# A change to a kernel

A Trainium2 kernel in Tile for eight cores. Each change is traced through the code before it is run; then its result is given, and at the end why.

## The inputs

From the reference program:

~~~python
kernel_name = 'mk_prb_d1_jaxref_r8_9a3f7e'
_drawn_inputs = setup_float32
def setup_float32(seed: int=0):
    np.random.seed(seed)
    _w = jnp.asarray
    def _L0_attn_setup():
        import jax, jax.numpy as jnp
        import numpy as np
        B, S, E, H = (4, 256, 128, 16)
        D = E // H
        def _split_heads(x):
            b, s, _ = x.shape
            return x.reshape(b, s, H, D).transpose(0, 2, 1, 3)
        key = jax.random.key(0)
        ks = jax.random.split(key, 6)
        scale = 1.0 / np.sqrt(E)
        return {'inputs': jax.random.normal(ks[0], (B, S, E), dtype=jnp.float32), 'Wq': jax.random.normal(ks[1], (E, E), dtype=jnp.float32) * scale, 'bq': jnp.zeros((E,), dtype=jnp.float32), 'Wk': jax.random.normal(ks[2], (E, E), dtype=jnp.float32) * scale, 'bk': jnp.zeros((E,), dtype=jnp.float32), 'Wv': jax.random.normal(ks[3], (E, E), dtype=jnp.float32) * scale, 'bv': jnp.zeros((E,), dtype=jnp.float32), 'Wo': jax.random.normal(ks[4], (E, E), dtype=jnp.float32) * scale, 'bo': jnp.zeros((E,), dtype=jnp.float32)}
    _L0_attn_in = _L0_attn_setup()
    def _L0_ffn_setup():
        import jax, jax.numpy as jnp
        import numpy as np
        TOP_K = 2
        key = jax.random.key(0)
        k0, k1, k2, k3, k4 = jax.random.split(key, 5)
        B, S, D, H, E = (4, 256, 128, 256, 8)
        x = jax.random.normal(k0, (B, S, D), dtype=jnp.float32)
        router_w = jax.random.normal(k1, (E, D), dtype=jnp.float32) * D ** (-0.5)
        w_gate = jax.random.normal(k2, (E, D, H), dtype=jnp.float32) * D ** (-0.5)
        w_up = jax.random.normal(k3, (E, D, H), dtype=jnp.float32) * D ** (-0.5)
        w_down = jax.random.normal(k4, (E, H, D), dtype=jnp.float32) * H ** (-0.5)
        return {'x': x, 'router_w': router_w, 'w_gate': w_gate, 'w_up': w_up, 'w_down': w_down}
    _L0_ffn_in = _L0_ffn_setup()
    _d = {'L0_attn_inputs': _L0_attn_in['inputs'], 'L0_attn_Wq': _L0_attn_in['Wq'], 'L0_attn_bq': _L0_attn_in['bq'], 'L0_attn_Wk': _L0_attn_in['Wk'], 'L0_attn_bk': _L0_attn_in['bk'], 'L0_attn_Wv': _L0_attn_in['Wv'], 'L0_attn_bv': _L0_attn_in['bv'], 'L0_attn_Wo': _L0_attn_in['Wo'], 'L0_attn_bo': _L0_attn_in['bo'], 'L0_ffn_router_w': _L0_ffn_in['router_w'], 'L0_ffn_w_gate': _L0_ffn_in['w_gate'], 'L0_ffn_w_up': _L0_ffn_in['w_up'], 'L0_ffn_w_down': _L0_ffn_in['w_down']}
    _x0 = _d['L0_attn_inputs']
    _d['L0_attn_inputs'] = jax.random.normal(jax.random.fold_in(jax.random.key(0), 1), (4, 1024, 128), dtype=_x0.dtype)
    del _x0
    return _d
def setup_float32(seed=0):
    import zlib
    import numpy as np
    out = dict(_drawn_inputs(seed))
    spreads = {'L0_attn_bq': (0.0, 0.8),
     'L0_attn_bk': (0.0, 0.8),
     'L0_attn_bv': (0.0, 0.1),
     'L0_attn_bo': (0.0, 0.1)}
    factors = {}
    for name, (base, spread) in spreads.items():
        noise = np.random.default_rng([zlib.crc32(name.encode()), seed]).standard_normal(out[name].shape)
        drawn = base * np.exp(spread * noise) if base else spread * noise
        out[name] = jnp.asarray(drawn.astype(out[name].dtype))
    for name, factor in factors.items():
        out[name] = (out[name] * factor).astype(out[name].dtype)
    return out
def setup_inputs():
    return {k: jnp.asarray(v).astype(jnp.bfloat16) for k, v in setup_float32(0).items()}
~~~

## The kernel

This version passes the check below.

~~~python
import concourse.bass as bass
from concourse import mybir
from concourse.libnrt import (
    PhysicalAddress,
    get_dma_mask_from_physical,
    logical_to_physical_core_id,
)
F32 = mybir.dt.float32
BF16 = mybir.dt.bfloat16
I32 = mybir.dt.int32
ALU = mybir.AluOpType
ACT = mybir.ActivationFunctionType
AX = mybir.AxisListType
SAFE_SCORE = 70.0
def input_shard_spec():
    return {"L0_attn_inputs": (("core_a", "core_b"), "hbm", None)}
def _constants(nc, cp):
    ident = cp.tile([128, 128], BF16, name="ident")
    nc.gpsimd.memset(ident[:], 1.0)
    nc.gpsimd.affine_select(
        out=ident[:], in_=ident[:], compare_op=ALU.is_equal, fill=0.0,
        base=0, pattern=[[-1, 128]], channel_multiplier=1,
    )
    scr = cp.tile([128, 2], F32, name="scr")
    nc.gpsimd.memset(scr[:], 1e-5)
    vext = cp.tile([128, 8, 16, 9], BF16, name="vext")
    nc.gpsimd.memset(vext[:, :, :, 8:9], 1.0)
    recv = cp.tile([128, 8, 512], BF16, name="recv")
    nc.gpsimd.memset(recv[:, 1:8].bitcast(F32), 0.0)
    xnTo = cp.tile([128, 512], BF16, name="xnTo")
    return ident, scr, vext, recv, xnTo
def kernel(tc, ins, outs):
    nc = tc.nc
    out = outs[0]
    x_in = ins["L0_attn_inputs"]
    Wq, Wk, Wv, Wo = (ins["L0_attn_" + n] for n in ("Wq", "Wk", "Wv", "Wo"))
    bq, bk, bv, bo = (ins["L0_attn_" + n] for n in ("bq", "bk", "bv", "bo"))
    rw, wg, wu, wd = (ins["L0_ffn_" + n] for n in ("router_w", "w_gate", "w_up", "w_down"))
    PE, DVE, POOL, SP, ACTE = (
        mybir.EngineType.PE,
        mybir.EngineType.DVE,
        mybir.EngineType.Pool,
        mybir.EngineType.SP,
        mybir.EngineType.Activation,
    )
    INV = 1.0 / (8.0**0.5)
    with (
        tc.sbuf_pool(name="const", bufs=1) as cp,
        tc.sbuf_pool(name="pp", bufs=3) as ppool,
        tc.sbuf_pool(name="hp", bufs=3) as hpool,
        tc.psum_pool(name="ps", bufs=1) as ps,
        tc.psum_pool(name="pw", bufs=1) as pw,
        tc.psum_pool(name="po", bufs=1) as po,
        tc.manual_schedule(),
        tc.collective(
            replica_groups=[list(range(8))],
            shared_outs=[(consts := _constants(nc, cp))[3][:], consts[4][:]], sems=4,
        ) as cc,
    ):
        ident, scr, vext, recv, xnTo = consts
        xs = cp.tile([128, 4, 128], BF16, name="xs")
        x_rows = x_in[0].rearrange("(p j) d -> p j d", j=4)
        nc.sync.dma_start(out=xs[:, 0:2], in_=x_rows[:, 0:2])
        nc.sync.dma_start(out=xs[:, 2:4], in_=x_rows[:, 2:4])
        wqk = cp.tile([128, 2, 128], BF16, name="wqk")
        wg_sb = cp.tile([128, 8, 256], BF16, name="wg_sb")
        nc.sync.dma_start(out=wg_sb[:, 0:4], in_=wg[0:4].rearrange("e d h -> d e h"))
        nc.sync.dma_start(out=wqk[:, 1], in_=Wk[:, :])
        nc.sync.dma_start(out=wqk[:, 0], in_=Wq[:, :])
        bqk = cp.tile([128, 2], BF16, name="bqk")
        nc.sync.dma_start(out=bqk[:, 0:1], in_=bq[:].unsqueeze(1))
        nc.sync.dma_start(out=bqk[:, 1:2], in_=bk[:].unsqueeze(1))
        rw_sb = cp.tile([8, 128], BF16, name="rw_sb")
        nc.sync.dma_start(out=rw_sb[:], in_=rw[:, :])
        nc.sync.dma_start(out=wg_sb[:, 4:8], in_=wg[4:8].rearrange("e d h -> d e h"))
        wvo = cp.tile([128, 2, 128], BF16, name="wvo")
        nc.sync.dma_start(out=wvo[:, 0], in_=Wv[:, :])
        bvo_bc = cp.tile([128, 2, 128], BF16, name="bvo_bc")
        nc.sync.dma_start(out=bvo_bc[:, 0], in_=bv[:].unsqueeze(0).to_broadcast([128, 128]))
        wu_sb = cp.tile([128, 8, 256], BF16, name="wu_sb")
        nc.sync.dma_start(out=bvo_bc[:, 1], in_=bo[:].unsqueeze(0).to_broadcast([128, 128]))
        wd_sb = cp.tile([128, 8, 2, 128], BF16, name="wd_sb")
        ones = cp.tile([128, 512], BF16, name="ones")
        nc.vector.memset(ones[:], 1.0)
        bcol = cp.tile([128, 2], F32, name="bcol")
        nc.scalar.activation(scr[:, 0:1], scr[:, 1:2], ACT.Sqrt)
        idv = ident[:].rearrange("p (g s d) -> p s g d", g=2, s=8)
        km = cp.tile([128, 8], F32, name="km")
        nc.vector.tensor_reduce(out=km[:], in_=idv, axis=AX.XY, op=ALU.add)
        kone = cp.tile([128, 9], F32, name="kone")
        nc.vector.tensor_reduce(out=kone[:, 0:8], in_=idv[:, :, :, 0], axis=AX.X, op=ALU.add)
        nc.vector.tensor_copy(out=kone[:, 8:9], in_=kone[:, 0:1])
        qm = cp.tile([128, 8], F32, name="qm")
        nc.vector.tensor_scalar(
            out=qm[:], in0=kone[:, 1:9], scalar1=-1.0, scalar2=1.0, op0=ALU.mult, op1=ALU.add
        )
        blk = cp.tile([128, 16], F32, name="blk")
        nc.vector.tensor_reduce(
            out=blk[:], in_=ident[:].rearrange("p (h d) -> p h d", d=8), axis=AX.X, op=ALU.add
        )
        warm = ps.tile([128, 2, 512], F32, name="warm", offset=8192)
        for i in range(54):
            nc.tensor.matmul(warm[:, i % 2, 0:64], lhsT=ones[:, 0:128], rhs=ones[:, 0:64], start=True, stop=True)
        stats = cp.tile([128, 4, 6], F32, name="stats")
        mv = cp.tile([128, 4, 2], F32, name="mv")
        rstd = cp.tile([128, 4], F32, name="rstd")
        std = cp.tile([128, 4], F32, name="std")
        xn = cp.tile([128, 4, 128], BF16, name="xn")
        xnTm = cp.tile([128, 512], BF16, name="xnTm")
        xnT = (xnTm, xnTo)
        def ln_stats(a, b):
            for j in range(a, b):
                nc.vector.bn_stats(out=stats[:, j], in_=xs[:, j])
            for j in range(a, b):
                nc.vector.bn_aggr(out=mv[:, j], in_=stats[:, j])
            nc.scalar.activation(std[:, a:b], mv[:, a:b, 1], ACT.Sqrt, bias=scr[:, 1:2])
        def ln_apply(j):
            nc.vector.tensor_scalar(
                out=xn[:, j], in0=xs[:, j], scalar1=mv[:, j, 0:1], scalar2=rstd[:, j : j + 1],
                op0=ALU.subtract, op1=ALU.mult,
            )
        qc = cp.tile([128, 512], BF16, name="qc")
        kc = cp.tile([128, 2, 512], BF16, name="kc")
        qT = cp.tile([128, 8, 512], BF16, name="qT")
        kT = cp.tile([128, 8, 2, 512], BF16, name="kT")
        tg = cp.tile([128, 16, 512], F32, name="tg")
        def xtrans(js, pool, tag):
            tp = pool.tile([128, len(js), 128], BF16, name="tp", tag=tag)
            for i, j in enumerate(js):
                nc.tensor.transpose(tp[:, i], xn[:, j], ident[:])
            return tp
        def proj(i, h, pool, tag):
            w = pool.tile([128, 512], F32, name="w", tag=tag)
            nc.tensor.matmul(w[:], lhsT=wqk[:, i], rhs=xnT[h][:], start=True, stop=True)
            return w
        def wgate(c):
            return wg_sb[:, c // 2, (c % 2) * 128 : (c % 2 + 1) * 128]
        def gate_tanh(c0, nc_, t0, nt, r):
            gp = ps.tile([128, nc_, nt], F32, name="gp", offset=4096 * r)
            for c in range(c0, c0 + nc_):
                nc.tensor.matmul(
                    gp[:, c - c0], lhsT=wgate(c), rhs=xnTm[:, t0 : t0 + nt], start=True, stop=True,
                )
            nc.scalar.activation(tg[:, c0 : c0 + nc_, t0 : t0 + nt], gp[:], ACT.Tanh, scale=0.5)
        def kset(s, h):
            nc.gpsimd.tensor_scalar(
                out=kT[:, s, h], in0=kc[:, h], scalar1=km[:, s : s + 1], scalar2=kone[:, s + 1 : s + 2],
                op0=ALU.mult, op1=ALU.add,
            )
        def qset(s):
            nc.gpsimd.tensor_scalar(
                out=qT[:, s], in0=qc[:], scalar1=qm[:, s : s + 1], scalar2=0.0, op0=ALU.mult, op1=ALU.add
            )
        def bias(dst, w, i, a):
            nc.vector.tensor_scalar(
                out=dst, in0=w[:], scalar1=bcol[:, i : i + 1], scalar2=0.0, op0=ALU.add, op1=ALU.max,
                accum_out=am[:, 0, a : a + 1],
            )
        def lowest(src, a):
            nc.vector.tensor_scalar(
                out=junk[:], in0=src, scalar1=-1.0, scalar2=0.0, op0=ALU.mult, op1=ALU.max,
                accum_out=am[:, 1, a : a + 1],
            )
        def arms():
            for arm in tc.SwitchCoreId([POOL], n=128):
                base = arm.logical - arm.logical % 8
                yield arm, arm.logical % 8, [
                    logical_to_physical_core_id(base + k, arm.node_id_4) % 128 for k in range(8)
                ]
        def swap():
            for arm, r, phys in arms():
                to = PhysicalAddress.from_phys(phys[r ^ 1], node_id=arm.node_id_4)
                cc.remote_dma(
                    xnTo[:], xnTm[:], remote_sem=cc.sems[3], pid=to.pnc, routing_id=to.rid,
                    dma_engine_mask=get_dma_mask_from_physical(phys[r], phys[r ^ 1]),
                )
                cc.wait_entry_barrier(synchronizes=[recv[:], xnTo[:]])
                cc.wait_inc(
                    cc.sems[3], get_dma_mask_from_physical(phys[r ^ 1], phys[r]).bit_count(), acquire=[xnTo[:]]
                )
        def flat(t):
            return t[:].rearrange("p j t -> p (j t)")
        xmT = cp.tile([128, 4, 128], BF16, name="xmT")
        rwT = cp.tile([128, 8], BF16, name="rwT")
        lgc = cp.tile([128, 5, 8], F32, name="lgc")
        lg = cp.tile([128, 4, 8], F32, name="lg")
        mw = cp.tile([128, 4, 8], F32, name="mw")
        mx8 = cp.tile([128, 4, 8], F32, name="mx8")
        rep = cp.tile([128, 4, 8], F32, name="rep")
        sel = cp.tile([128, 4, 8], F32, name="sel")
        th = cp.tile([128, 4, 8], F32, name="th")
        gs = cp.tile([128, 4], F32, name="gs")
        gate = cp.tile([128, 4, 8], BF16, name="gate")
        am = cp.tile([128, 3, 3], F32, name="am")
        junk = cp.tile([128, 512], BF16, name="junk")
        pr = cp.tile([128, 1], F32, name="pr")
        bmax = cp.tile([1, 1], F32, name="bmax")
        okf = cp.tile([1, 1], I32, name="okf")
        def match(j):
            nc.vector.match_replace(out=rep[:, j], in_to_replace=mx8[:, j], in_values=lg[:, j], imm_value=-3.0e38)
        ln_stats(0, 2)
        ln_stats(2, 4)
        nc.gpsimd.tensor_copy(out=bcol[:], in_=bqk[:])
        nc.scalar.activation(scr[:, 0:1], scr[:, 1:2], ACT.Exp)
        nc.vector.reciprocal(rstd[:, 0:2], std[:, 0:2])
        ln_apply(0)
        ln_apply(1)
        nc.vector.reciprocal(rstd[:, 2:4], std[:, 2:4])
        tr = ps.tile([128, 4, 128], BF16, name="tr", offset=0)
        for j in range(4):
            nc.tensor.transpose(tr[:, j], xs[:, j], ident[:])
        ta = xtrans((0, 1), pw, "w")
        ln_apply(2)
        nc.vector.tensor_copy(out=xnTm[:, 0:256], in_=flat(ta))
        ln_apply(3)
        gate_tanh(0, 4, 0, 256, 1)
        tb = xtrans((2, 3), po, "o")
        gate_tanh(4, 4, 0, 256, 2)
        tw = pw.tile([128, 8], BF16, name="tw", tag="w")
        nc.tensor.transpose(tw[:], rw_sb[:], ident[0:8, 0:8])
        nc.vector.tensor_copy(out=xnTm[:, 256:512], in_=flat(tb))
        nc.vector.tensor_copy(out=xmT[:], in_=tr[:])
        nc.vector.tensor_copy(out=rwT[:], in_=tw[:])
        swap()
        gate_tanh(0, 4, 256, 256, 0)
        ko = proj(1, 0, po, "o")
        cq = proj(0, 0, pw, "w")
        bias(kc[:, 0], ko, 1, 1)
        bias(qc[:], cq, 0, 0)
        gate_tanh(4, 4, 256, 256, 1)
        nc.scalar.dma_start(out=wu_sb[:], in_=wu[:].rearrange("e d h -> d e h"))
        gate_tanh(8, 2, 0, 512, 2)
        ko = proj(1, 1, po, "o")
        gate_tanh(10, 2, 0, 512, 0)
        nc.scalar.dma_start(out=wd_sb[:], in_=wd[:].rearrange("e (c p) d -> p e c d", p=128))
        w = pw.tile([128, 5, 8], F32, name="w", tag="w")
        for j in range(4):
            nc.tensor.matmul(w[:, j], lhsT=xmT[:, j], rhs=rwT[:], start=True, stop=True)
        nc.tensor.matmul(w[:, 4], lhsT=ones[:, 0:128], rhs=rwT[:], start=True, stop=True)
        lowest(kc[:, 0], 1)
        bias(kc[:, 1], ko, 1, 2)
        lowest(qc[:], 0)
        lowest(kc[:, 1], 2)
        nc.vector.tensor_tensor(out=am[:, 2], in0=am[:, 0], in1=am[:, 1], op=ALU.max)
        nc.vector.scalar_tensor_tensor(
            out=pr[:], in0=am[:, 2, 1:2], scalar=am[:, 2, 2:3], in1=am[:, 2, 0:1], op0=ALU.max, op1=ALU.mult
        )
        nc.scalar.dma_start(out=wvo[:, 1], in_=Wo[:, :])
        gate_tanh(12, 2, 0, 512, 1)
        gate_tanh(14, 2, 0, 512, 2)
        kset(0, 0)
        qset(0)
        kset(0, 1)
        kset(1, 0)
        qset(1)
        kset(1, 1)
        for s in range(2, 8):
            kset(s, 0)
            qset(s)
            kset(s, 1)
        def churn(at, n):
            nc.tensor.matmul(
                at[:, 0:n], lhsT=ones[:, 0:128], rhs=ones[:, 0:n], start=True, stop=True, skip_group_check=True
            )
        def vproj(h):
            w = (po if h else pw).tile([128, 512], F32, name="w", tag="o" if h else "w")
            if not h:
                for _ in range(3):
                    churn(w, 512)
            for j in range(4):
                nc.tensor.matmul(
                    w[:, j * 128 : (j + 1) * 128], lhsT=xnT[h][:, j * 128 : (j + 1) * 128], rhs=wvo[:, 0],
                    start=True, stop=True,
                )
            return w
        bd_ps = po.tile([1, 16], F32, name="bd_ps", tag="o")
        nc.tensor.matmul(bd_ps[:], lhsT=pr[:], rhs=blk[:], start=True, stop=True)
        nc.vector.reduce_max(out=bmax[:], in_=bd_ps[:], axis=AX.X)
        nc.vector.tensor_scalar(out=okf[:], in0=bmax[:], scalar1=SAFE_SCORE / INV, scalar2=None, op0=ALU.is_le)
        nc.vector.tensor_copy(out=lgc[:], in_=w[:])
        nc.vector.tensor_tensor(
            out=mw[:], in0=mv[:, :, 0].unsqueeze(2).to_broadcast([128, 4, 8]),
            in1=lgc[:, 4].unsqueeze(1).to_broadcast([128, 4, 8]), op=ALU.mult,
        )
        nc.vector.tensor_tensor(out=lg[:], in0=lgc[:, 0:4], in1=mw[:], op=ALU.subtract)
        nc.vector.tensor_tensor(
            out=lg[:], in0=lg[:], in1=rstd[:].unsqueeze(2).to_broadcast([128, 4, 8]), op=ALU.mult
        )
        nc.scalar.activation(th[:], lg[:], ACT.Tanh, scale=0.5)
        def vbias(h, w):
            nc.vector.tensor_tensor(
                out=vext[:, 4 * h : 4 * h + 4, :, 0:8],
                in0=w[:].rearrange("p (b h d) -> p b h d", h=16, d=8),
                in1=bvo_bc[:, 0].rearrange("p (h d) -> p h d", d=8).unsqueeze(1).to_broadcast([128, 4, 16, 8]),
                op=ALU.add,
            )
        gT = cp.tile([8, 512], BF16, name="gT")
        gD = nc.dram_tensor("gD", [8, 512], BF16)
        gB = cp.tile([128, 8, 512], BF16, name="gB")
        xge = cp.tile([128, 8, 512], BF16, name="xge")
        xbo = cp.tile([128, 4, 128], F32, name="xbo")
        def gate_bc():
            w = pw.tile([128, 512], F32, name="w", tag="w")
            w = w[0:8]
            for j in range(4):
                nc.tensor.matmul(
                    w[:, j * 128 : (j + 1) * 128], lhsT=gate[:, j], rhs=ident[:], start=True, stop=True
                )
            nc.vector.tensor_copy(out=gT[:], in_=w)
            nc.sync.dma_start(out=gD[:], in_=gT[:])
            for e in range(0, 8, 4):
                nc.sync.dma_start(
                    out=gB[:, e : e + 4], in_=gD[e : e + 4].unsqueeze(0).to_broadcast([128, 4, 512])
                )
            nc.gpsimd.tensor_tensor(
                out=xbo[:], in0=xs[:], in1=bvo_bc[:, 1].unsqueeze(1).to_broadcast([128, 4, 128]), op=ALU.add
            )
        def scale_x(e):
            nc.vector.tensor_tensor(out=xge[:, e], in0=gB[:, e], in1=xnTm[:], op=ALU.mult)
        hT = cp.tile([128, 16, 512], BF16, name="hT")
        def gm(c, n=0):
            w = pw.tile([128, 512], F32, name="w", tag="w")
            for _ in range(n):
                churn(w, 512)
            nc.tensor.matmul(w[:], lhsT=wgate(c), rhs=xnTm[:], start=True, stop=True)
            nc.vector.scalar_tensor_tensor(
                out=hT[:, c], in0=tg[:, c], scalar=1.0, in1=w[:], op0=ALU.add, op1=ALU.mult
            )
        def up(c):
            w = pw.tile([128, 512], F32, name="w", tag="w")
            nc.tensor.matmul(
                w[:], lhsT=wu_sb[:, c // 2, (c % 2) * 128 : (c % 2 + 1) * 128], rhs=xge[:, c // 2],
                start=True, stop=True,
            )
            nc.vector.tensor_tensor(out=hT[:, c], in0=hT[:, c], in1=w[:], op=ALU.mult)
        res = cp.tile([128, 4, 128], F32, name="res")
        accs = []
        def down_mm(out, j, c, start, stop):
            nc.tensor.matmul(
                out, lhsT=hT[:, c, j * 128 : (j + 1) * 128], rhs=wd_sb[:, c // 2, c % 2],
                start=start, stop=stop, skip_group_check=True,
            )
        def down(j, c, start=False, stop=False):
            if start:
                accs.append(pw.tile([128, 4, 128], F32, name="acc", tag="w"))
            down_mm(accs[0][:, j], j, c, start, stop)
            if stop:
                nc.vector.tensor_tensor(out=res[:], in0=accs[0][:], in1=xbo[:], op=ALU.add)
        def beside(p):
            return o_ps[p][:, 288:416].unsqueeze(1) if p == 0 else o_ps[p][:, 256:512].rearrange(
                "p (j d) -> p j d", j=2
            )
        def down_o(p, c):
            for i, j in enumerate(((0,), (2, 3))[p]):
                down_mm(beside(p)[:, i], j, c, False, False)
        def down_o_end(p):
            x = xbo[:, (0, 2)[p] : (1, 4)[p]]
            nc.vector.tensor_tensor(out=x, in0=beside(p), in1=x, op=ALU.add)
        pieces = [(slice(0, 2), slice(0, 128)), (slice(2, 4), slice(0, 64)), (slice(2, 4), slice(64, 128))]
        sizes = [256, 128, 128]
        pairs = [(p, s, kb) for p in range(3) for s in range(8) for kb in range(8)]
        steps = []
        while pairs:
            n = (2 if len(steps) % 2 or len(pairs) == 4 else 4) * 256 // sizes[pairs[0][0]]
            steps.append(pairs[:n])
            pairs = pairs[n:]
        NS = len(steps)
        def place(k):
            w = [i * sizes[p] for i, (p, *_) in enumerate(steps[k])]
            n = (w[-1] + 512) // 512
            return [tuple((g * n + c // 512, c % 512) for g in range(2)) for c in w], 2 * n
        o_ps = {}
        outb = cp.tile([128, 4, 128], BF16, name="outb")
        at = cp.tile([128, 4, 16, 8], BF16, name="at")
        atT = cp.tile([128, 4, 128], BF16, name="atT")
        def scores(k, st=None):
            at, nb = place(k)
            st = st or ps.tile([128, nb, 512], F32, name="st", offset=8192 if k % 2 else 0)
            for (p, s, kb), ats in zip(steps[k], at):
                tiles, rows = pieces[p]
                for g, (u, c) in enumerate(ats):
                    nc.tensor.matmul(
                        st[:, u, c : c + sizes[p]].rearrange("p (j r) -> p j r", j=2),
                        lhsT=kT[64 * g : 64 * g + 64, s, kb // 4, (kb % 4) * 128 : (kb % 4 + 1) * 128],
                        rhs=qT[64 * g : 64 * g + 64, s].rearrange("p (j r) -> p j r", j=4)[:, tiles, rows],
                        start=True, stop=True,
                    )
            return st
        ahead_st = [scores(0), ps.tile([128, 2, 512], F32, name="st", offset=8192)]
        ok = nc.values_load(okf[0:1, 0:1], engines=[PE, DVE], min_val=0, max_val=1)
        with tc.If(ok == 0, preferred_fallthrough_block=False):
            for j in range(4):
                nm = hpool.tile([128, 8, 2, 64], BF16, name="nm")
                nc.vector.memset(nm[:], 0.0)
                for h in range(16):
                    g, s = divmod(h, 8)
                    r = 8 * ((s + 1) % 8)
                    sc = ahead_st[0][:, 2 * (h % 2) : 2 * (h % 2) + 2]
                    for kk in range(2):
                        nc.tensor.matmul(
                            sc[:, kk],
                            lhsT=qT[64 * g : 64 * g + 64, s, j * 128 : (j + 1) * 128],
                            rhs=kT[64 * g : 64 * g + 64, s, kk],
                            start=True, stop=True,
                        )
                    nc.vector.tensor_reduce(
                        out=nm[:, s, g, r : r + 1], in_=sc, axis=AX.XY, op=ALU.max, negate=True,
                    )
                nt = ahead_st[1][:, 0].bitcast(BF16).rearrange("p (s t) -> p s t", s=8)
                for s in range(8):
                    nc.tensor.transpose(nt[:, s], nm[:, s].rearrange("p g c -> p (g c)"), ident[:])
                nc.vector.tensor_tensor(
                    out=qT[:, :, j * 128 : (j + 1) * 128], in0=qT[:, :, j * 128 : (j + 1) * 128],
                    in1=nt, op=ALU.add,
                )
            scores(0, ahead_st[0])
        scores(1, ahead_st[1])
        def pvmul(pair, pts):
            p, s, kb = pair
            nj, j0 = sizes[p] // 128, (0, 2, 3)[p]
            fresh = p not in o_ps
            if fresh:
                o_ps[p] = po.tile([128, 512], F32, name="o_ps", tag="o")
            o4 = o_ps[p][:, 0 : 144 * nj].rearrange("p (j h d) -> p j h d", j=nj, h=16)
            for g in range(2):
                h = 8 * g + s
                for j in range(nj):
                    nc.tensor.matmul(
                        o4[:, j, h], lhsT=pts[g][:, j * 128 : (j + 1) * 128], rhs=vext[:, kb, h],
                        start=fresh, stop=(s == 7 and kb == 7 and g == 1 and j == nj - 1),
                        skip_group_check=True,
                    )
                    fresh = False
            if s % 2 and kb == 7:
                o = o_ps[p][:, 0 : 144 * nj].rearrange("p (x f t d) -> p x f t d", f=4, t=2, d=9)[:, :, s // 2]
                a = at[:, j0 : j0 + nj].rearrange("p j h d -> p (j h d)").rearrange(
                    "p (x f t d) -> p x f t d", f=4, t=2, d=8
                )[:, :, s // 2]
                rl = hpool.tile([128, 2 * nj, 2, 1], F32, name="rl")
                nc.vector.reciprocal(rl[:], o[:, :, :, 8:9])
                nc.vector.tensor_tensor(
                    out=a, in0=o[:, :, :, 0:8], in1=rl[:].to_broadcast([128, 2 * nj, 2, 8]), op=ALU.mult
                )
                if p < 2 and s == 7:
                    down_o_end(p)
        def attr(p):
            j0, nj = (0, 2, 3)[p], sizes[p] // 128
            atp = pw.tile([128, nj, 128], BF16, name="atp", tag="w")
            for j in range(nj):
                nc.tensor.transpose(atp[:, j], at[:, j0 + j].rearrange("p h d -> p (h d)"), ident[:])
            nc.vector.tensor_copy(out=atT[:, j0 : j0 + nj], in_=atp[:])
        def finish(p):
            tiles, rows = pieces[p]
            q0, n = (0, 256, 384)[p], sizes[p] // 2
            aT = atT[:].rearrange("p j t -> p (j t)")
            w = pw.tile([128, 2, 128], F32, name="w", tag="w")
            for j in range(2):
                nc.tensor.matmul(
                    w[rows, j], lhsT=aT[:, q0 + j * n : q0 + (j + 1) * n], rhs=wvo[:, 1], start=True, stop=True
                )
            nc.vector.tensor_tensor(out=outb[rows, tiles], in0=w[rows], in1=res[rows, tiles], op=ALU.add)
        rhl = cp.tile([128, 2, 2, 128], BF16, name="rhl")
        def split():
            nc.vector.tensor_copy(out=rhl[:, 0], in_=res[:, 2:4])
            nc.vector.tensor_tensor(out=rhl[:, 1], in0=res[:, 2:4], in1=rhl[:, 0], op=ALU.subtract)
        def finish_base():
            rows = pieces[2][1]
            last = [ps.tile([128, 128], F32, name="last", offset=4096 + 2048 * j) for j in range(2)]
            for j in range(2):
                for i in range(2):
                    nc.tensor.matmul(
                        last[j][rows], lhsT=ident[:, rows], rhs=rhl[:, i, j], start=i == 0, stop=False
                    )
            return last
        def finish_last(last):
            rows = pieces[2][1]
            aT = atT[:].rearrange("p j t -> p (j t)")
            for j in range(2):
                nc.tensor.matmul(
                    last[j][rows], lhsT=aT[:, 384 + j * 64 : 448 + j * 64], rhs=wvo[:, 1],
                    start=False, stop=True,
                )
            nc.vector.tensor_copy(out=outb[rows, 2], in_=last[0][rows])
            nc.scalar.copy(out=outb[rows, 3], in_=last[1][rows])
        ov = out[:].rearrange("b (h p j) d -> p (b h) (j d)", h=2, p=128, j=4)
        def gather(p):
            tiles, rows = pieces[p]
            cols = slice(tiles.start * 128, tiles.stop * 128)
            mine = outb[:].rearrange("p j d -> p (j d)")[rows, cols]
            nc.sync.dma_start(out=ov[rows, 0, cols], in_=mine)
            for arm, r, phys in arms():
                masks = [get_dma_mask_from_physical(phys[k], phys[0]) for k in range(8)]
                if r == 0:
                    cc.wait_inc(
                        cc.sems[p], sum(m.bit_count() for m in masks[1:]), acquire=[recv[rows, :, cols]]
                    )
                else:
                    to = PhysicalAddress.from_phys(phys[0], node_id=arm.node_id_4)
                    cc.remote_dma(
                        recv[rows, r, cols], mine,
                        remote_sem=cc.sems[p], pid=to.pnc, routing_id=to.rid, dma_engine_mask=masks[r],
                    )
            cuts = (64, 112, 128) if p == 2 else (rows.start, rows.stop)
            for lo, hi in zip(cuts, cuts[1:]):
                nc.sync.dma_start(out=ov[lo:hi, 1:8, cols], in_=recv[lo:hi, 1:8, cols])
        def top_two():
            for j in range(4):
                nc.vector.max(out=mx8[:, j], in_=lg[:, j])
            nc.vector.memset(mx8[:, :, 2:8], 3.0e38)
            for j in range(4):
                match(j)
        def gates():
            nc.vector.tensor_scalar(out=th[:], in0=th[:], scalar1=1.0, scalar2=0.5, op0=ALU.add, op1=ALU.mult)
            nc.vector.tensor_tensor(out=sel[:], in0=rep[:], in1=lg[:], op=ALU.not_equal)
            nc.vector.tensor_tensor(out=th[:], in0=th[:], in1=sel[:], op=ALU.mult)
            nc.vector.reduce_sum(out=gs[:], in_=th[:], axis=AX.X)
            nc.vector.tensor_scalar(out=gs[:], in0=gs[:], scalar1=1e-10, scalar2=2.0, op0=ALU.add, op1=ALU.mult)
            nc.vector.reciprocal(gs[:], gs[:])
            nc.vector.tensor_tensor(
                out=gate[:], in0=th[:], in1=gs[:].unsqueeze(2).to_broadcast([128, 4, 8]), op=ALU.mult
            )
        def idle(*ns):
            w = pw.tile([128, 512], F32, name="w", tag="w")
            for n in ns:
                churn(w, n)
        late, early, done = {0: [(gm, 0, 4)], 1: [(gate_bc,)]}, {}, {}
        LEAD = 8
        units = [(gm, c) for c in range(1, LEAD)]
        for c in range(16):
            units += [(up, c)] + [(gm, c + LEAD)] * (c + LEAD < 16)
        for i, (f, c) in enumerate(units):
            k = 2 + i
            d = (late, early)[k % 2].setdefault(k, [])
            if f is up:
                done[c] = k
                if c % 2 == 0:
                    d.append((scale_x, c // 2))
            d.append((f, c))
        FIRST = k + 1
        side = []
        for p, ks in enumerate((range(2, 21), range(25, 32))):
            left = list(range(16))
            for k in ks:
                for c in [c for c in left if done[c] + 1 < k][: p + 1]:
                    early.setdefault(k, []).append((down_o, p, c))
                    left.remove(c)
            side += [(j, c) for c in left for j in ((0,), (2, 3))[p]]
        side = sorted(side + [(1, c) for c in range(16)], key=lambda u: u[1])
        side = [(down, j, c, i == 0, i == len(side) - 1) for i, (j, c) in enumerate(side)]
        side += [(split,), "next", (attr, 0), "next", (finish, 0), (gather, 0), "next"]
        side += [(attr, 1), "next", (finish, 1), (gather, 1)]
        print(NS, FIRST, len(side), done, {k: len(v) for k, v in early.items()})
        def run(items, budget):
            while items and budget > 0:
                it = items.pop(0)
                if it == "next":
                    return
                it[0](*it[1:])
                budget -= it[0] is down
        top_two()
        for h, w in enumerate([vproj(0), vproj(1)]):
            vbias(h, w)
        gates()
        todo = []
        for k in range(NS):
            st = ahead_st[k]
            where, n = place(k)
            pt = ppool.tile([128, n, 512], BF16, name="pt", tag="p%d" % (k % 2))
            nc.scalar.activation(pt[:], st[:, 0:n], ACT.Exp, scale=INV)
            if 1 <= k < NS - 1:
                ahead_st.append(scores(k + 1))
            for f, *a in early.get(k, []):
                f(*a)
            while todo:
                pair, pts = todo.pop(0)
                pvmul(pair, pts)
                if pair[1] % 2 and pair[2] == 7:
                    break
            for pair, w in zip(steps[k], where):
                todo.append((pair, [pt[:, u, c : c + sizes[pair[0]]] for u, c in w]))
            for f, *a in late.get(k, []):
                f(*a)
            if k == NS - 2:
                base = finish_base()
            if k >= FIRST:
                if k < NS - 2 and (not side or type(side[0]) is not tuple or side[0][0] is not down):
                    idle(512)
                run(side, 5 if k % 2 else 7)
        assert not side
        for pair, pts in todo:
            pvmul(pair, pts)
        attr(2)
        finish_last(base)
        gather(2)
~~~

## The check

Each version is built for the chip and then run in the instruction-level simulator with its race detector on. The run must end, and the outputs must be finite and agree with the reference within bounds. A version can fail by a data race, a semaphore race, a deadlock, NaN or inf, wrong values, a read of memory that it has not written, or a refusal by the build. The simulator fills memory that was never written with NaN and refuses most reads of bytes that still belong to an earlier tile. Tile gives a tile its slot at its first write; tiles of one tag take their slots in the order in which the code first writes them, while other ready work may be reordered; a deadlock over slots is found when the kernel is built.

## Change 1, to the kernel above

~~~diff
--- before.py
+++ after.py
@@ -46,7 +46,7 @@
     INV = 1.0 / (8.0**0.5)
     with (
         tc.sbuf_pool(name="const", bufs=1) as cp,
-        tc.sbuf_pool(name="pp", bufs=3) as ppool,
+        tc.sbuf_pool(name="pp", bufs=4) as ppool,
         tc.sbuf_pool(name="hp", bufs=3) as hpool,
         tc.psum_pool(name="ps", bufs=1) as ps,
         tc.psum_pool(name="pw", bufs=1) as pw,
@@ -361,24 +361,35 @@
         pairs = [(p, s, kb) for p in range(3) for s in range(8) for kb in range(8)]
         steps = []
         while pairs:
-            n = (2 if len(steps) % 2 or len(pairs) == 4 else 4) * 256 // sizes[pairs[0][0]]
+            n = w = 0
+            while n < len(pairs) and w < 768:
+                w += sizes[pairs[n][0]]
+                n += 1
             steps.append(pairs[:n])
             pairs = pairs[n:]
         NS = len(steps)
         def place(k):
-            w = [i * sizes[p] for i, (p, *_) in enumerate(steps[k])]
-            n = (w[-1] + 512) // 512
-            return [tuple((g * n + c // 512, c % 512) for g in range(2)) for c in w], 2 * n
+            w = [sizes[p] for p, *_ in steps[k]]
+            cols = [sum(w[:i]) for i in range(len(w))]
+            full = cols[-1] + w[-1] > 512
+            split = 256 * full
+            return [
+                [(2, g * 256 + c) if c < split else (g, c - split) for g in range(2)] for c in cols
+            ], 2 + full
         o_ps = {}
         outb = cp.tile([128, 4, 128], BF16, name="outb")
         at = cp.tile([128, 4, 16, 8], BF16, name="at")
         atT = cp.tile([128, 4, 128], BF16, name="atT")
         def scores(k, st=None):
             at, nb = place(k)
-            st = st or ps.tile([128, nb, 512], F32, name="st", offset=8192 if k % 2 else 0)
-            for (p, s, kb), ats in zip(steps[k], at):
-                tiles, rows = pieces[p]
-                for g, (u, c) in enumerate(ats):
+            st = st or ps.tile([128, nb, 512], F32, name="st", offset=6144 * (k % 2))
+            items = list(zip(steps[k], at))
+            shared = [it for it in items if it[1][0][0] == 2]
+            apart = [it for it in items if it[1][0][0] != 2]
+            for two in zip(shared + apart, apart + shared):
+                for g, ((p, s, kb), ats) in enumerate(two):
+                    tiles, rows = pieces[p]
+                    u, c = ats[g]
                     nc.tensor.matmul(
                         st[:, u, c : c + sizes[p]].rearrange("p (j r) -> p j r", j=2),
                         lhsT=kT[64 * g : 64 * g + 64, s, kb // 4, (kb % 4) * 128 : (kb % 4 + 1) * 128],
@@ -386,7 +397,7 @@
                         start=True, stop=True,
                     )
             return st
-        ahead_st = [scores(0), ps.tile([128, 2, 512], F32, name="st", offset=8192)]
+        ahead_st = [scores(0), ps.tile([128, 3, 512], F32, name="st", offset=6144)]
         ok = nc.values_load(okf[0:1, 0:1], engines=[PE, DVE], min_val=0, max_val=1)
         with tc.If(ok == 0, preferred_fallthrough_block=False):
             for j in range(4):
@@ -395,7 +406,7 @@
                 for h in range(16):
                     g, s = divmod(h, 8)
                     r = 8 * ((s + 1) % 8)
-                    sc = ahead_st[0][:, 2 * (h % 2) : 2 * (h % 2) + 2]
+                    sc = ahead_st[h % 2][:, 0:2]
                     for kk in range(2):
                         nc.tensor.matmul(
                             sc[:, kk],
@@ -406,7 +417,7 @@
                     nc.vector.tensor_reduce(
                         out=nm[:, s, g, r : r + 1], in_=sc, axis=AX.XY, op=ALU.max, negate=True,
                     )
-                nt = ahead_st[1][:, 0].bitcast(BF16).rearrange("p (s t) -> p s t", s=8)
+                nt = ahead_st[1][:, 2].bitcast(BF16).rearrange("p (s t) -> p s t", s=8)
                 for s in range(8):
                     nc.tensor.transpose(nt[:, s], nm[:, s].rearrange("p g c -> p (g c)"), ident[:])
                 nc.vector.tensor_tensor(
@@ -524,21 +535,21 @@
             for n in ns:
                 churn(w, n)
         late, early, done = {0: [(gm, 0, 4)], 1: [(gate_bc,)]}, {}, {}
-        LEAD = 8
+        LEAD = 9
         units = [(gm, c) for c in range(1, LEAD)]
         for c in range(16):
             units += [(up, c)] + [(gm, c + LEAD)] * (c + LEAD < 16)
         for i, (f, c) in enumerate(units):
             k = 2 + i
-            d = (late, early)[k % 2].setdefault(k, [])
+            d = late.setdefault(k, [])
             if f is up:
                 done[c] = k
-                if c % 2 == 0:
-                    d.append((scale_x, c // 2))
             d.append((f, c))
+            if i + 1 < len(units) and units[i + 1][0] is up and units[i + 1][1] % 2 == 0:
+                d.append((scale_x, units[i + 1][1] // 2))
         FIRST = k + 1
         side = []
-        for p, ks in enumerate((range(2, 21), range(25, 32))):
+        for p, ks in enumerate((range(2, 23), range(25, 33))):
             left = list(range(16))
             for k in ks:
                 for c in [c for c in left if done[c] + 1 < k][: p + 1]:
@@ -565,7 +576,7 @@
         for k in range(NS):
             st = ahead_st[k]
             where, n = place(k)
-            pt = ppool.tile([128, n, 512], BF16, name="pt", tag="p%d" % (k % 2))
+            pt = ppool.tile([128, n, 512], BF16, name="pt", tag="p")
             nc.scalar.activation(pt[:], st[:, 0:n], ACT.Exp, scale=INV)
             if 1 <= k < NS - 1:
                 ahead_st.append(scores(k + 1))
@@ -580,12 +591,12 @@
                 todo.append((pair, [pt[:, u, c : c + sizes[pair[0]]] for u, c in w]))
             for f, *a in late.get(k, []):
                 f(*a)
-            if k == NS - 2:
+            if k == NS - 1:
                 base = finish_base()
             if k >= FIRST:
                 if k < NS - 2 and (not side or type(side[0]) is not tuple or side[0][0] is not down):
                     idle(512)
-                run(side, 5 if k % 2 else 7)
+                run(side, 7)
         assert not side
         for pair, pts in todo:
             pvmul(pair, pts)
~~~

### Trace

1. The hunks in order.
 - `ppool` goes from 3 to 4 buffers.
 - `steps` packs pairs to a width of 768.
 - `place` puts a shared part in bank 2 of a three-bank `st`.
 - `scores` uses offset `6144 * (k % 2)` and a new matmul order.
 - `ahead_st[1]` becomes three banks at 6144.
 - In the `If`, `sc` uses `ahead_st[h % 2][:, 0:2]` and `nt` uses `ahead_st[1][:, 2]`.
 - `LEAD` is 9, all units go to `late`, and `scale_x` moves one unit ahead.
 - The `down_o` ranges become 2..22 and 25..32.
 - `pt` has the single tag "p".
 - `finish_base` moves to `NS - 1`, and the `run` budget is 7.

2. Step packing. Piece 0 has 64 pairs of width 256, three to a step, so steps 0..20 hold pairs 0..62. Step 21 takes pair 63 (256) plus pairs 64..67 (4 × 128), total 768. Then six pairs a step: step k starts at 68 + 6(k-22), so step 41 holds 182..187 and step 42 the last four, width 512. NS = 43.

3. Does `place` cover every column that the Exp reads?
 - Three pairs of 256: cols 0, 256, 512, `split` 256. The first goes to (2, 0) and (2, 256), the others to (g, 0) and (g, 256). All 3 × 512 columns are written.
 - Step 21: the 256-wide pair fills bank 2, and the four 128s fill (g, 0..511).
 - Six 128s: cols 0 and 128 go to bank 2 at 0, 128, 256, 384; the rest fill banks 0 and 1.
 - Step 42: `full` is False, `split` 0, two banks fully written.
 No piece crosses a bank, and `pt` slices use the same (u, c) and each pair's own size. There is no unwritten read.

4. PSUM extents. An even `st` is bytes 0..6143 (banks 0-2), an odd one 6144..12287 (banks 3-5); `pw` and `po` take a bank each, eight in all. The earlier `gp` tiles at 4096·r overlap both, but their Tanh reads precede in code and Tile's slot tracking orders the new writers. `scores(k+1)` reuses the banks of step k-1, whose Exp is already issued.

5. Can two row tiles write bank 2 together? g=0 uses partitions 0-63 and g=1 uses 64-127. The Trainium skill's PSUM page says different row tiles may not access one bank at the same time, and that software must keep them apart. Bank 0 receives only g=0 and bank 1 only g=1.
 - Three pairs A, B, C: `shared + apart` is A, B, C and `apart + shared` is B, C, A. Issue order is A0(bank 2), B1(1), B0(0), C1(1), C0(0), A1(2).
 - Six pairs: A0 C1 B0 D1 C0 E1 D0 F1 E0 A1 F0 B1. Bank 2 is written by A0 and B0, then by A1 and B1.
 - Step 21: A0 B1 B0 C1 C0 D1 D0 E1 E0 A1.
 - Step 42: `shared` is empty, so each pair goes to banks 0 and 1.
 The TensorE page has MATMULs start and end in program order. With three pairs, A1 also follows B1 and C1 in its own row tile, 512 columns of streaming, while A0 ends after 256 plus about 128 cycles of drain. With six, B0 ends near 256, and A1 follows four g=1 matmuls of 128. Step 21 leaves at least as much. The overlapping neighbours are always in different banks.

6. The fallback branch. Even h writes banks 0-1, odd h banks 3-4, and `nt` bank 5; no two are the same. At h=8 the row tile changes to g=1 on banks 0-1, but h=6's reduction read them, so Tile orders the write after that read. `scores(0, ahead_st[0])` then rewrites all of tile 0. On the other path `scores(1, ahead_st[1])` is the first use of `ahead_st[1]`.

7. `pt` slots: 4 × 3 × 512 × 2 = 12288 bytes, below the earlier 3 × (4096 + 2048) = 18432. Can a slot wait close a cycle? At step k the list holds step k-1 and at most a leftover of k-2. Breaks fall at pairs 15, 31, 47, 63, 79, 95, 111, 127; pair 15 is first in step 5, so two pairs wait one step. Three live tiles fit in four.

8. Units: gm 1..8 at k=2..9, up 0 at 10, gm 9 at 11, alternating to gm 15 at 23, up 7 at 24, up 8..15 at 25..32. `FIRST` = 33. `scale_x(0)` comes after gm 8 at k=9, `scale_x(3)` after gm 14 at 21, `scale_x(4)` after up 7 at 24, `scale_x(7)` after up 13 at 30. Each precedes its `up`, and `gB` is written from k=1. Every hT[c] is written by `gm` before `up` multiplies it.

9. `down_o` for p=0: condition `done[c] + 1 < k` gives c0 at 12, c1 at 14, and on to c5 at 22. Does k=22 still precede `down_o_end(0)`? Pair 63 is in step 21 and is handled in k=22 after `early`, so the matmul is in time. `o_ps[0]` exists since k=1, and its first PV matmul cleared the bank's bits, so columns 288:416 start by overwriting.

10. `down_o` for p=1: `o_ps[1]` is made at k=23, first use is k=25. c0,1 at 25; c2,3; c4,5; c6,7 at 28; c8,9; c10,11 at 30; c12 at 31; c13 at 32. Pair 127 is last in step 31. The break at 95 leaves two at k=27, that at 111 leaves four at k=30; both are drained the next step. Pair 127 thus runs in k=32 after `early`. In time again.

11. The side list: j=0 lacks c 6..15 (10), j=2,3 lack c 14,15 (4), j=1 needs 16, so 30 downs. From k=33: 7, 14, 21, 28 by k=36, then two more and `split` at 37. attr 0 at 38, finish and gather 0 at 39, attr 1 at 40, finish and gather 1 at 41. The list is empty, so the assert holds. `idle` is skipped while `side[0]` is a down, so the single `pw` slot held by `acc` is not asked for. The last `up` is at k=32, before `acc`.

12. `finish_base` at k=42 needs `rhl`, written at 37. Its tiles are banks 2 and 3. Step 42's `st` covers 0..4095 only; bank 2 belonged to step 40 and bank 3 to step 41, both with Exp issued earlier. No later scores take those banks, so the open accumulation survives until `finish_last`.

13. Weighing: no fault was reached on any schedule traced. The riskiest new access is A1 into bank 2, shared with A0 of the other row tile. The line `for two in zip(shared + apart, apart + shared):` closes it by putting the two at opposite ends of the step. The residual risk is a checker stricter about row tiles than that timing. The forecast is a pass.

Verdict before the run: it passes the check (chance of passing: 84 in 100).

### Result

The version failed with a data race.

~~~text
concourse.bass_interp.WorkerRaceCondition: Worker process crashed during simulation: 1 (exit code 1), 2 (exit code 1), 3 (exit code 1), 4 (exit code 1), 5 (exit code 1), 6 (exit code 1)
Worker 1 raised bass_rust.PsumBankConflict: PSUM bank conflict (core 0): PE WRITE(st_640) and the earlier PE WRITE(st_640) both use PSUM bank 2, partitions 0-31, and nothing orders them: the earlier instruction is PE instruction #193 and engine PE is only synchronized with PE instructions through #186. PSUM collision: two Tensor Engine matmuls from different row tiles (stationary operands at SBUF partitions 0 and 64, tiling mode 64x128) write the same PSUM bank quadrant (partitions 0-127 and 0-127) without ordering. The PE array runs different row tiles of one tiling mode concurrently; on trn2 [cut]
Prior Instruction I-641 :  PE Matmult wait:S[Pool_88]>=8 out=[dt.float32@st_640_set+1024:[[1536, 128], [1, 256]]] in=[dt.bfloat16@qT_224_set:[[4096, 64], [1, 256]], dt.bfloat16@kT_225_set:[[8192, 64], [1, 128]]] start_tensor_calc=True stop_tensor_calc=True tile_size=(64, 128) tile_position=(0, 0) ldweights=False  layer=timed_kernel
Current Instruction I-646 :  PE Matmult out=[dt.float32@st_640_set+1280:[[1536, 128], [1, 256]]] in=[dt.bfloat16@qT_224_set+262144:[[4096, 64], [1, 256]], dt.bfloat16@kT_225_set+524288:[[8192, 64], [1, 128]]] start_tensor_calc=True stop_tensor_calc=True tile_size=(64, 128) tile_position=(64, 0) ldweights=False  update:S[PE_88]+=6 layer=timed_kernel
Prior Instruction Traceback:
File "kernel.py", line 400, in kernel
ahead_st = [scores(0), ps.tile([128, 3, 512], F32, name="st", offset=6144)]
File "kernel.py", line 393, in scores
nc.tensor.matmul(
~~~

## Trying a fix

The message names two PE writes into `st_640`, bank 2: I-641 at element 1024, tile position (0, 0), and I-646 at 1280, position (64, 0). They are A0 and A1 of `scores(0)`, first and last of its six matmuls. PE instruction #193 is the earlier; PE is synchronized only through #186. Part of the message is cut. `place` sets off the fault by giving both `g` halves of a pair to bank 2. The order of `zip(shared + apart, apart + shared)` puts distance, not a wait, between them; step 5 took distance for safety. Every full step repeats it. One repair is to keep one row tile per bank within a step. Dealing whole banks, three a step, supplies this without waits. Sorting by `g` also matches the branch's first writes to banks 0 and 1.

~~~diff
--- before.py
+++ after.py
@@ -360,21 +360,16 @@
         sizes = [256, 128, 128]
         pairs = [(p, s, kb) for p in range(3) for s in range(8) for kb in range(8)]
-        steps = []
+        banks = []
         while pairs:
-            n = w = 0
-            while n < len(pairs) and w < 768:
-                w += sizes[pairs[n][0]]
-                n += 1
-            steps.append(pairs[:n])
+            n = 512 // sizes[pairs[0][0]]
+            banks += [(g, pairs[:n]) for g in range(2)]
             pairs = pairs[n:]
+        steps = [sorted(banks[i : i + 3], key=lambda b: b[0]) for i in range(0, len(banks), 3)]
         NS = len(steps)
         def place(k):
-            w = [sizes[p] for p, *_ in steps[k]]
-            cols = [sum(w[:i]) for i in range(len(w))]
-            full = cols[-1] + w[-1] > 512
-            split = 256 * full
             return [
-                [(2, g * 256 + c) if c < split else (g, c - split) for g in range(2)] for c in cols
-            ], 2 + full
+                (i * sizes[pair[0]], u, g, pair)
+                for u, (g, held) in enumerate(steps[k]) for i, pair in enumerate(held)
+            ]
         o_ps = {}
         outb = cp.tile([128, 4, 128], BF16, name="outb")
@@ -382,19 +377,13 @@
         atT = cp.tile([128, 4, 128], BF16, name="atT")
         def scores(k, st=None):
-            at, nb = place(k)
-            st = st or ps.tile([128, nb, 512], F32, name="st", offset=6144 * (k % 2))
-            items = list(zip(steps[k], at))
-            shared = [it for it in items if it[1][0][0] == 2]
-            apart = [it for it in items if it[1][0][0] != 2]
-            for two in zip(shared + apart, apart + shared):
-                for g, ((p, s, kb), ats) in enumerate(two):
-                    tiles, rows = pieces[p]
-                    u, c = ats[g]
-                    nc.tensor.matmul(
-                        st[:, u, c : c + sizes[p]].rearrange("p (j r) -> p j r", j=2),
-                        lhsT=kT[64 * g : 64 * g + 64, s, kb // 4, (kb % 4) * 128 : (kb % 4 + 1) * 128],
-                        rhs=qT[64 * g : 64 * g + 64, s].rearrange("p (j r) -> p j r", j=4)[:, tiles, rows],
-                        start=True, stop=True,
-                    )
+            st = st or ps.tile([128, len(steps[k]), 512], F32, name="st", offset=6144 * (k % 2))
+            for c, u, g, (p, s, kb) in sorted(place(k)):
+                tiles, rows = pieces[p]
+                nc.tensor.matmul(
+                    st[:, u, c : c + sizes[p]].rearrange("p (j r) -> p j r", j=2),
+                    lhsT=kT[64 * g : 64 * g + 64, s, kb // 4, (kb % 4) * 128 : (kb % 4 + 1) * 128],
+                    rhs=qT[64 * g : 64 * g + 64, s].rearrange("p (j r) -> p j r", j=4)[:, tiles, rows],
+                    start=True, stop=True,
+                )
             return st
         ahead_st = [scores(0), ps.tile([128, 3, 512], F32, name="st", offset=6144)]
@@ -574,7 +563,8 @@
         gates()
         todo = []
+        halves = {}
         for k in range(NS):
             st = ahead_st[k]
-            where, n = place(k)
+            n = len(steps[k])
             pt = ppool.tile([128, n, 512], BF16, name="pt", tag="p")
             nc.scalar.activation(pt[:], st[:, 0:n], ACT.Exp, scale=INV)
@@ -588,6 +578,10 @@
                 if pair[1] % 2 and pair[2] == 7:
                     break
-            for pair, w in zip(steps[k], where):
-                todo.append((pair, [pt[:, u, c : c + sizes[pair[0]]] for u, c in w]))
+            for c, u, g, pair in place(k):
+                half = pt[:, u, c : c + sizes[pair[0]]]
+                if g:
+                    todo.append((pair, [halves.pop(pair), half]))
+                else:
+                    halves[pair] = half
             for f, *a in late.get(k, []):
                 f(*a)
~~~

Each bank of a step now has one `g`, and its next user comes after an Exp. The 128 banks still make 43 steps, with two banks in the last. The new risk is a pair whose halves lie in neighbouring steps: `pt` then lives until step k+2, three live tiles in four slots. Pair 63 is still handled at k=22, pair 127 at k=32, both after `early`. A second fault hidden behind the first remains possible, but the counts favour a pass. Chance of passing: 85 in 100.

The patched version passed the check.

The run confirms that giving each bank one `g` clears the reported conflict; the patched version was not run on a chip. The patch cures the fault without an added wait and keeps three-bank steps. It gives up the even split of `g` within a step. "its next user comes after an Exp" is false of step 0's three banks: the branch can rewrite banks 0 and 1 before the Exp, first with the same `g`, and `scores(0, ahead_st[0])` at its end rewrites bank 2 with the same `g`. Sorting by `g` was not tested alone.

## Why change 1 failed

The message states the deciding rule: different row tiles of one tiling mode run concurrently, so two writes to one bank quadrant need an ordering. In the kernel before the change, `g * n + c // 512` kept the halves in separate banks.

The Trainium skill's PSUM page likewise reports measured collisions. Whether a chip would collide here is unclear: A1 follows 512 streamed columns of its own row tile, while A0 streams 256. That points to no overlap, but nothing guarantees it and it was not run.

The trace in hindsight. Step 5 went wrong. It quoted the rule that software must keep row tiles apart, then closed the suspicion with a cycle estimate: "The overlapping neighbours are always in different banks." It looked for no dependency or semaphore between A0 and A1, and the printed loop holds only `nc.tensor.matmul` calls, so no other engine's work stands there to supply a wait.

Step 13 repeated the error, although it named the right pair and admitted that a stricter checker might object. Its "no fault was reached on any schedule traced" rests on step 5.

Step 6 missed the entry to the branch. There h=0 writes bank 1 with `g` 0 after `scores(0)` left a `g` 1 write in it, and no printed line reads that bank in between. The patched version has `g` 0 in banks 0 and 1.

The counts in steps 2, 8 and 11 hold. Step 7's list of breaks leaves out those at 143, 159 and 175; each leaves at most four pairs, which the next step drains, so its bound of three live tiles stands.

To carry over. When a change lets matmuls from different row tiles of one tiling mode write the same quadrant of one PSUM bank, look for a synchronization between the two; spacing in the issue order does not stand in for one.
